# A change to a kernel

A Trainium2 kernel in raw Bass. Each change is traced through the code before it is run; then its result is given, and at the end why.

## The inputs

From the reference program:

~~~python
kernel_name = 'mk_early_fusion_d1_tok_img768_r4_f15a4a'
~~~

The reference program's inputs, by name, type and shape:

~~~text
x: float32 [64, 3, 224, 224]
txt: float32 [64, 128, 192]
L0_tok_ln_gamma: float32 [3840]
L0_tok_ln_beta: float32 [3840]
L0_tok_W: float32 [3840, 192]
L0_tok_b: float32 [192]
L0_attn_norm_scale: float32 [192]
L0_attn_norm_bias: float32 [192]
L0_attn_W_attn: float32 [192, 576]
L0_attn_b_attn: float32 [576]
L0_attn_W_proj: float32 [192, 192]
L0_attn_b_proj: float32 [192]
L0_attn_sinks: float32 [12]
L0_attn_rezero: float32 [1]
L0_ffn_slots: float32 [64, 192]
L0_ffn_scale: float32 [64]
L0_ffn_fc1_weight: float32 [64, 192, 768]
L0_ffn_fc1_bias: float32 [64, 768]
L0_ffn_fc2_weight: float32 [64, 768, 192]
L0_ffn_fc2_bias: float32 [64, 192]
L0_ffn_norm_weight: float32 [192]
~~~

## The kernel

This version passes the check below. Parts that the changes do not touch are left out, as marked.

~~~python
from contextlib import ExitStack
import concourse.bass as bass
from concourse import mybir
F32 = mybir.dt.float32
BF16 = mybir.dt.bfloat16
ACT = mybir.ActivationFunctionType
ALU = mybir.AluOpType
AX = mybir.AxisListType
B = 64
C = 3
IMG = 224
PATCH = 16
GRID = IMG // PATCH
D = 192
HALF = D // 2
TXT = 128
PATCHES = GRID * GRID
T = PATCHES + TXT
TILE = PATCHES // 2
KP = PATCH * PATCH * 5 * C
ROWS = C * (PATCH + 2)
WIN2 = 9
EPS = 1e-5
NH = 12
HD = D // NH
PAIR = HD // 2
PARTS = 3
K_PART = [0, 0, 0, 1, 1, 2]
Q_PART = [0, 1, 2, 0, 1, 0]
SLOTS = len(K_PART)
SINK_ROW = SLOTS * HD
MAX_ROW = SINK_ROW + PARTS
STACK = MAX_ROW + PARTS
KEYS = T + 1
KTILES = [(0, 128, 0), (128, 128, 127), (256, KEYS - 256, 255)]
QTILES = [(0, 68), (68, 128), (196, 128)]
TTILES = [(0, TILE), (TILE, TILE), (2 * TILE, TXT)]
GROUPS = [(TILE, 0, 2), (TXT, 2, 3)]
STRIP = 32
EMBED_AT = [0, 5, 1, 0, 2, 0, 0, 0, 1, 0, 0, 4,
            1, 1, 1, 1, 1, 0, 0, 0, 0, 0, 0, 0]
EXPC = 295
MASKED = -1e30
NS = 64
F = 768
FC = F // 128
SQ, SE = 2, 2
SC, BK4, BK5, BK6, BK7 = 0, 4, 5, 6, 7
def early_fusion_kernel(nc, x, txt, gamma, beta, W, bias, nscale, nbias, Wa, ba, Wproj, bp, sinks, rezero, slots, scale,
                        fc1, b1, fc2, b2, nw, ident_c, causal_c, cos_c, sin_c, mult_c, out):
    wscr = nc.dram_tensor("centred_weights", (KP, D), F32, kind="Internal").ap()
    himg = nc.dram_tensor("residual_image", (2 * B, TILE, D), F32, kind="Internal").ap()
    htxt = nc.dram_tensor("residual_text", (B, TXT, D), F32, kind="Internal").ap()
    cscr = nc.dram_tensor("combine_weights", (B, NS, T), F32, kind="Internal").ap()
    oscr = nc.dram_tensor("expert_outputs", (B, NS, D), F32, kind="Internal").ap()
    with ExitStack() as ctx:
        def sb(name, shape, dt=F32, c=ctx):
            return c.enter_context(nc.sbuf_tensor(name, shape, dt))
        ps = ctx.enter_context(nc.psum_tensor("ps", [128, 8, 512], F32))
        ident = sb("ident", [128, 128])
        y_all = sb("y_all", [HALF + 1, 2, NS, B])
        with ExitStack() as layers:
# ... lines 63 to 74 left out
            KN = KP // 128
            QROW = PATCH * 5 * C
            with ExitStack() as work:
                def tmp(name, shape, dt=F32):
                    return work.enter_context(nc.sbuf_tensor(name, shape, dt))
                def sem(name):
                    return work.enter_context(nc.semaphore(name))
# ... lines 82 to 103 left out
                def row(v):
                    return v.rearrange("(o d) -> o d", o=1)
                with nc.Block() as block:
                    @block.sync
                    def _(sp):
                        loads = [
                            (wn[:], W.rearrange("(p k) d -> p k d", k=KN)),
                            (gm[:], gamma.rearrange("(p k) -> p k", k=KN)),
                            (bt[:], beta.rearrange("(p k) -> p k", k=KN)),
                            (biasb[:], row(bias).broadcast_to((128, D))),
                            (wa[:], Wa.rearrange("(c p) n -> p c n", c=2)),
                            (bar[:], row(ba)),
                            (wp[0:HALF], Wproj.rearrange("(c p) n -> p c n", c=2)),
                            (wp[HALF:HALF + 1, 0, :], row(bp)),
                            (rz[:], row(rezero).broadcast_to((HALF + 1, 1))),
                            (nwb[:], row(nw).broadcast_to((128, D))),
                            (sl[:], slots),
                            (scl[:], scale.rearrange("(s o) -> s o", o=1)),
                            (sink_r[:], row(sinks)),
                            (ident[:], ident_c), (causal_f[:], causal_c),
                            (cos_t[:], cos_c), (sin_t[:], sin_c),
                        ]
                        for dst, src in loads:
                            sp.dma_start(dst, src).then_inc(loaded, 16)
                        for dst, src in ((ns, nscale), (nb, nbias)):
                            sp.dma_start(dst[:], src.rearrange("(c p) -> p c", c=2),
                                         allow_slow_non_contiguous=True).then_inc(loaded, 16)
                        sp.dma_start(window_w[:, :, D:D + 1], mult_c.unsqueeze(2), allow_slow_non_contiguous=True).then_inc(loaded, 16)
                        sp.wait_ge(loaded, 16 * 20)
                        sp.wait_ge(centred, 1)
                        sp.dma_start(wscr.rearrange("(p k) d -> p k d", k=KN), wn[:]).then_inc(stored, 16)
                        sp.wait_ge(stored, 16)
                        sp.wait_ge(zeroed, 2)
                        wv5 = wscr.rearrange("(r q s c) d -> s c r q d", r=PATCH, s=5, c=C)
                        n = 0
                        for s in range(5):
                            lo, hi = {3: (0, PATCH - 1), 4: (1, PATCH)}.get(s, (0, PATCH))
                            dr = {3: 1, 4: -1}.get(s, 0)
                            for c in range(C):
                                sp.dma_start(shifted[s][PATCH * c + lo:PATCH * c + hi], wv5[s, c, lo + dr:hi + dr]
                                             ).then_inc(shifts_in, 16)
                                n += 1
                        top = C * PATCH
                        sp.dma_start(shifted[3][top:top + C], wv5[3, :, 0]).then_inc(shifts_in, 16)
                        sp.dma_start(shifted[4][top + C:top + 2 * C], wv5[4, :, PATCH - 1]).then_inc(shifts_in, 16)
                        sp.wait_ge(shifts_in, 16 * (n + 2))
                        sp.wait_ge(window_sum, 1)
                        sp.dma_start(window_w[0:ROWS, :, 0:D], acc[:, 0:WIN2]).then_inc(placed, 16)
                        sp.dma_start(window_w[ROWS:2 * ROWS, :, 0:D], acc[:, WIN2:2 * WIN2]).then_inc(placed, 16)
                        sp.wait_ge(bias_rows, 1)
                        sp.dma_start(wqk[HALF:HALF + 1, 0], brow[:]).then_inc(placed, 16)
                        sp.dma_start(wv[HALF:HALF + 1, 0], bvrow[:]).then_inc(placed, 16)
                        sp.wait_ge(placed, 64)
                    @block.gpsimd
                    def _(pool):
                        pool.memset(wmean[:], 1.0 / KP)
                        pool.memset(half_c[:], 0.5)
                        for s in range(5):
                            pool.memset(shifted[s][:], 0.0)
                        pool.memset(acc[:], 0.0).then_inc(zeroed, 1)
                        pool.drain().then_inc(zeroed, 1)
                        pool.wait_ge(slot_sq, 1)
                        pool.tensor_tensor(sn[:], sn[:], half_c[:], ALU.pow).then_inc(slot_norm, 1)
                    @block.vector
                    def _(dve):
                        dve.wait_ge(loaded, 16 * 20)
                        dve.tensor_tensor_reduce(out=slsq[:], in0=sl[:], in1=sl[:], scale=1.0, scalar=0.0, op0=ALU.mult,
                                                 op1=ALU.add, accum_out=sn[:]).then_inc(slot_sq, 1)
                        dve.tensor_scalar(wp[:, 0, :], wp[:, 0, :], rz[:, 0:1], None, ALU.mult)
                        dve.tensor_scalar(wp[0:HALF, 1, :], wp[0:HALF, 1, :], rz[0:HALF, 0:1], None, ALU.mult)
                        dve.tensor_copy(ident_b[:], ident[:])
                        dve.tensor_copy(causal[:], causal_f[:])
                        dve.wait_ge(sums, 1)
                        dve.tensor_tensor(hb[:], ps[:, 0, 0:D], biasb[:], ALU.add)
                        dve.tensor_tensor(wn[:], wn[:], gm[:].unsqueeze(2).broadcast_to((128, KN, D)), ALU.mult
                                          ).then_inc(scaled, 1)
                        dve.wait_ge(slot_norm, 1)
                        dve.tensor_scalar(sn[:], sn[:], 1e-5, None, ALU.max)
                        dve.drain()
                        dve.reciprocal(sn[:], sn[:])
                        dve.drain()
                        dve.tensor_scalar(sl[:], sl[:], sn[:, 0:1], scl[:, 0:1], ALU.mult, ALU.mult).then_inc(slot_ready, 1)
                        dve.wait_ge(bias_mm, 1)
                        dve.tensor_tensor(bar[:, 0:512], ps[0:1, 2, :], bar[:, 0:512], ALU.add)
                        dve.tensor_tensor(bar[:, 512:3 * D], ps[0:1, 3, 0:3 * D - 512], bar[:, 512:3 * D], ALU.add)
                        for c in range(2):
                            dve.tensor_scalar(wa[:, c, :], wa[:, c, :], ns[:, c:c + 1], None, ALU.mult)
                        dve.drain()
                        for side in range(2):
                            k = 0.25 if side == 0 else 1.0
                            for e in range(2):
                                for c in range(2):
                                    src = wa[:, c, D * side:D * side + D].rearrange("p (h i e) -> p i h e", h=NH, e=2)[:, :, :, e]
                                    dve.tensor_scalar(wqk[0:HALF, c, 2 * side + e, :].rearrange("p (i h) -> p i h", h=NH),
                                                      src, k, None, ALU.mult)
                                src = bar[:, D * side:D * side + D].rearrange("p (h i e) -> p i h e", h=NH, e=2)[:, :, :, e]
                                dve.tensor_scalar(brow[:, 2 * side + e, :].rearrange("p (i h) -> p i h", h=NH), src, k, None,
                                                  ALU.mult)
                        dve.tensor_copy(wv[0:HALF], wa[:, :, 2 * D:3 * D])
                        dve.tensor_copy(bvrow[:], bar[:, 2 * D:3 * D])
                        dve.tensor_copy(sink_p[:, 0], sink_r[:])
                        dve.drain()
                        dve.tensor_tensor(sink_rest[:], sink_r[:], sink_p[:, 0], ALU.subtract)
                        dve.drain()
                        dve.tensor_copy(sink_p[:, 1], sink_rest[:])
                        dve.drain()
                        dve.tensor_tensor(sink_p[:, 2], sink_rest[:], sink_p[:, 1], ALU.subtract).then_inc(bias_rows, 1)
                        dve.wait_ge(sums, 2)
                        mean = ps[:, 1, 0:D].unsqueeze(1).broadcast_to((128, KN, D))
                        dve.tensor_tensor(wn[:], wn[:], mean, ALU.subtract).then_inc(centred, 1)
                        dve.wait_ge(slot_mm, 1)
                        dve.tensor_copy(slots_t[:], ps[0:HALF, 4, 0:2 * NS].rearrange("p (c s) -> p c s", c=2))
                        dve.wait_ge(shifts_in, 16 * 17)
                        for s, col in ((0, 1), (1, 0), (2, 2), (3, 1), (4, 1)):
                            dve.drain()
                            last = dve.tensor_tensor(acc[:, col:col + PATCH], acc[:, col:col + PATCH], shifted[s][:], ALU.add)
                        last.then_inc(window_sum, 1)
                    @block.tensor
                    def _(pe):
                        pe.wait_ge(loaded, 16 * 20)
                        pe.wait_ge(zeroed, 1)
                        for k in range(KN):
                            mm = pe.matmul(ps[:, 0, 0:D], bt[:, k:k + 1].broadcast_to((128, 128)), wn[:, k, :],
                                           start=(k == 0), stop=(k == KN - 1))
                        mm.then_inc(sums, 1)
                        for bank, lo, hi in ((2, 0, 512), (3, 512, 3 * D)):
                            for c in range(2):
                                mm = pe.matmul(ps[0:1, bank, 0:hi - lo], nb[:, c:c + 1], wa[:, c, lo:hi], start=(c == 0),
                                               stop=(c == 1))
                        mm.then_inc(bias_mm, 1)
                        pe.wait_ge(scaled, 1)
                        for k in range(KN):
                            mm = pe.matmul(ps[:, 1, 0:D], wmean[:], wn[:, k, :], start=(k == 0), stop=(k == KN - 1))
                        mm.then_inc(sums, 1)
                        pe.wait_ge(slot_ready, 1)
                        for c in range(2):
                            mm = pe.transpose(ps[0:HALF, 4, NS * c:NS * (c + 1)], sl[:, HALF * c:HALF * (c + 1)],
                                              ident[0:NS, 0:NS])
                        mm.then_inc(slot_mm, 1)
            with ExitStack() as work:
                def tmp(name, shape, dt=F32):
                    return work.enter_context(nc.sbuf_tensor(name, shape, dt))
# ... lines 246 to 284 left out
                class Signal:
                    def __init__(self, name, per):
                        self.sem, self.per = work.enter_context(nc.semaphore(name)), per
                    def wait(self, engine, batch, k=None, apart=False):
                        k = self.per if k is None else k
                        if isinstance(batch, int):
                            if batch < 0:
                                return
                            if batch >= B:
                                batch, k = B - 1, self.per
                        if apart:
                            engine.wait_ge(prepared, 1)
                        engine.wait_ge(self.sem, batch * self.per + k)
                x_in, txt_in, held, stack_in = Signal("x_in", 160), Signal("txt_in", 16), Signal("held", 16), Signal("stack_in", 16 * 24)
# ... lines 299 to 306 left out
                p1_ready, p2_ready = Signal("p1_ready", 2), Signal("p2_ready", 2)
                max_ready, mpart_ready, mt_ready, l_scaled, lmax_ready, c_ready, dmax_ready = Signal("max_ready", NH), Signal("mpart_ready", 2), [Signal(f"mt_ready{g}", 1) for g in range(2)], Signal("l_scaled", 1), Signal("lmax_ready", 1), Signal("c_ready", 1), Signal("dmax_ready", 1)
                dn_ready, dp_ready, stat_ready, ln1_ready, xhat_ready = Signal("dn_ready", 1), Signal("dp_ready", 1), Signal("stat_ready", 1), Signal("ln1_ready", 1), Signal("xhat_ready", 1)
                yn_ready, rope_ready, h1_ready, ln2_ready, z_ready = Signal("yn_ready", 3), Signal("rope_ready", 2), Signal("h1_ready", 1), Signal("ln2_ready", 1), Signal("z_ready", 1)
                rot_ready, rest_ready, p3_ready, rstd1_ready, rstd2_ready, beta_ready = Signal("rot_ready", 2), Signal("rest_ready", 2), Signal("p3_ready", 2), Signal("rstd1_ready", 1), Signal("rstd2_ready", 1), Signal("beta_ready", 1)
                prepared, sinks_in = work.enter_context(nc.semaphore("prepared")), work.enter_context(nc.semaphore("sinks_in"))
                with nc.Block() as block:
                    @block.vector
                    def _(dve):
                        for t in (*xw, *kst, *qst, *vaug, xt, yt, *h_new, mv1, mv2, negmax, zss, stat1):
                            dve.memset(t[:], 0.0)
                        dve.memset(neg_half[:], -0.5)
                        dve.memset(eps[:], EPS)
                        dve.memset(zero[:], 0.0)
                        dve.memset(per_strip[:], 1.0 / STRIP)
                        dve.memset(pos_half[:], 0.5)
                        dve.memset(neg_one[:], -1.0)
                        for t in (lmax, lsum, mrest, rstd2):
                            dve.memset(t[:], 1.0)
                        dve.drain()
                        for i in range(2):
                            dve.memset(kst[i][SINK_ROW:128, :, 0:KEYS], 1.0)
                            dve.memset(qst[i][SINK_ROW:MAX_ROW], 1.0)
                            dve.memset(vaug[i][:, :, :, HD:HD + 1], 1.0)
                        dve.memset(xt[HALF:HALF + 1, 0, 1:KEYS], 1.0)
                        dve.memset(yt[HALF:HALF + 1, 0], 1.0)
                        dve.memset(y_all[HALF:HALF + 1, 0], 1.0)
                        dve.drain()
                        for i in range(2):
                            last = dve.memset(kst[i][SINK_ROW:MAX_ROW], 0.0)
                        last.then_inc(prepared, 1)
                    @block.sync
                    def _(sp):
                        sp.wait_ge(prepared, 1)
                        for i in range(2):
                            sp.dma_start(kst[i][SINK_ROW:MAX_ROW, :, 0:1], sink_p[:],
                                         allow_slow_non_contiguous=True).then_inc(sinks_in, 16)
                        sp.wait_ge(sinks_in, 32)
                def run(step, engine):
                    for b in range(-3, 3):
                        step(b, b % 2)
                    with engine.Fori(3, B - 4, 2) as b:
                        step(b, 1)
                        step(b + 1, 0)
                    for b in (B - 3, B - 2, B - 1, B):
                        step(b, b % 2)
                def has(batch):
                    return not isinstance(batch, int) or 0 <= batch < B
                block = work.enter_context(nc.Block())
                @block.sync
                def _(sp):
                    def one(t):
                        return t if isinstance(t, slice) else bass.ds(t, 1)
                    def load_image(b, i):
# ... lines 361 to 372 left out
                    def store_maxima(b, i, g):
                        mt_ready[g].wait(sp, b)
                        max_in[g].wait(sp, b - 1)
                        st_mm.wait(sp, b - 2)
                        sp.dma_start(qst[i][MAX_ROW:STACK, NH // 2 * g:NH // 2 * (g + 1), :], mt[g][:]).then_inc(max_in[g].sem, 16)
                    def stack(b, i, p, side):
                        st, which = ((qst[i], Q_PART), (kst[i], K_PART))[side]
                        for slot in range(SLOTS):
                            if which[slot] == p:
                                for e in range(SE):
                                    r = HD * slot + PAIR * e
                                    dst = st[r:r + PAIR] if side == 0 else st[r:r + PAIR, :, 1:KEYS]
                                    sp.dma_start(dst, part[p][:, side, e, :]).then_inc(stack_in.sem, 16)
                    def step(b, i):
                        if has(b):
                            xhat_ready.wait(sp, b)
                            h1_ready.wait(sp, b - 1, apart=True)
                            sp.dma_start(h_held[:], h_new[i][:]).then_inc(held.sem, 16)
                        if has(b + 1):
                            stack_in.wait(sp, b)
# ... lines 393 to 398 left out
                        if has(b + 2):
                            held.wait(sp, b)
                            txt_in.wait(sp, b + 1)
                            xhat_ready.wait(sp, b)
                            sp.dma_start(h_new[i][:, 2, :], txt[one(b + 2)].rearrange("o t d -> (o t) d")).then_inc(txt_in.sem, 16)
                        if has(b + 1):
                            p2_ready.wait(sp, b + 1)
# ... lines 406 to 415 left out
                        if has(b - 1):
                            ct_ready.wait(sp, b - 1)
                            c_out.wait(sp, b - 2)
                            sp.dma_start(cscr[one(b - 1)].rearrange("o s t -> (o s) t"), comb[:]).then_inc(c_out.sem, 16)
                        if has(b):
                            h1_ready.wait(sp, b)
                            h_out.wait(sp, b - 1)
                            sp.dma_start(himg[bass.ds(2 * b, 2)].rearrange("k p d -> p k d"), h1[0:TILE, 0:2]).then_inc(h_out.sem, 16)
                            sp.dma_start(htxt[one(b)].rearrange("o p d -> (o p) d"), h1[:, 2]).then_inc(h_out.sem, 16)
                    run(step, sp)
                    c_out.wait(sp, B - 1)
# ... lines 427 to 429 left out
                    def embed(b, i, n):
                        if n == 0:
                            x_in.wait(pe, b)
                            h1_ready.wait(pe, b - 3)
                        half, q = divmod(n, WIN2)
                        lo = TILE * PATCH * half + q
                        mm = pe.matmul(ps[0:TILE, BK7, half * (D + 1):(half + 1) * (D + 1)],
                                       xw_flat[i][:, lo:lo + PATCH * (TILE - 1) + 1:PATCH], window_w[:, q, :],
                                       start=(q == 0), stop=(q == WIN2 - 1))
                        if n == 2 * WIN2 - 1:
                            mm.then_inc(embed_mm.sem, 1)
# ... lines 441 to 453 left out
                    def square_sums(b):
                        strips_ready.wait(pe, b)
                        for half in range(2):
                            col = 2 * (D + 1) + half
                            mm = pe.matmul(ps[0:TILE, BK7, col:col + 1], strips[:, TILE * half:TILE * (half + 1)],
                                           per_strip[:], start=True, stop=True)
                        mm.then_inc(squares_mm.sem, 1)
# ... lines 461 to 513 left out
                    def token_values(b, tiles):
                        for t in tiles:
                            k0, nk, _ = KTILES[t]
                            for c in range(2):
                                k = HALF + 1 - c
                                mm = pe.matmul(ps[0:nk, (BK6, BK6, BK4)[t], D * (t % 2):D * (t % 2) + D],
                                               xt[0:k, c, k0:k0 + nk], wv[0:k, c, :], start=(c == 0), stop=(c == 1))
                            if t == 2:
                                mm.then_inc(v_mm.sem, 1)
                    def turn(dst_banks, src, n_src=None):
                        for c in range(2):
                            for t, (t0, nt) in enumerate(TTILES):
                                mm = pe.transpose(ps[0:HALF, dst_banks[c], t0:t0 + nt],
                                                  src[0:nt, t, HALF * c:HALF * (c + 1)], ident[0:nt, 0:nt])
                        return mm
                    def maxima(b, g):
                        for q, (q0, nq) in enumerate(QTILES):
                            mm = pe.transpose(ps[0:PARTS * NH // 2, (BK6, BK5)[g], :].bitcast(BF16)[:, q0:q0 + nq],
                                              mpart[g][0:nq, q].rearrange("p a h -> p (a h)"), ident_b[0:nq, 0:nq])
                        mm.then_inc(mt_mm.sem, 1)
# ... lines 534 to 614 left out
                        def project(side, e):
                            if side == 0 and e == 0:
                                xt_ready.wait(pe, b + 2)
                            if e == 0:
                                exp_ready.wait(pe, b, NH - 1 + side)
                            for c in range(2):
                                k = HALF + 1 - c
                                mm = pe.matmul(ps[0:HALF, SC + 2 * side + e, 0:T], wqk[0:k, c, 2 * side + e, :],
                                               xt[0:k, c, 1:KEYS], start=(c == 0), stop=(c == 1))
                            if e == 1:
                                mm.then_inc(qk_mm.sem, 1)
# ... lines 626 to 659 left out
                    def fn(out_, in_, f, **kw):
                        return nc.scalar.activation(out_, in_, f, **kw)
                    def split(b, which, done):
                        src, dst, need = ((rot, part[0], rot_ready), (rest, part[1], rest_ready))[which]
                        for side in range(2):
                            need.wait(act, b, side + 1)
                            if side == 0:
                                stack_in.wait(act, b - 1)
                            fn(dst[:, side], src[:, side], ACT.Copy).then_inc(done.sem, 1)
# ... lines 669 to 753 left out
                    def heads_out(b, g):
                        pv_mm.wait(act, b, g + 1)
                        if g == 0:
                            yr_mm.wait(act, b - 1)
                        fn(yraw[:, g, :], ps[:, BK6, 0:T], ACT.Copy).then_inc(pv_ready.sem, 1)
                    run(step, act)
                @block.vector
                def _(dve):
                    def over(tile):
                        return [tile[0:n, a:z_] for n, a, z_ in GROUPS]
                    def norm_stats(src, bnt, mv):
                        for t, (_, nt) in enumerate(TTILES):
                            dve.bn_stats(bnt[0:nt, t, :], src[0:nt, t, :])
                        dve.drain()
                        for t, (_, nt) in enumerate(TTILES):
                            last = dve.bn_aggr(mv[0:nt, t, :], bnt[0:nt, t, :])
                        return last
                    def step(b, i):
                        moe, att, front = has(b - 1), has(b), has(b + 2)
                        for h in range(NH):
# ... lines 774 to 783 left out
                            if moe and h == 9:
                                l_scaled.wait(dve, b - 1)
                                for n, t0, t1 in GROUPS:
                                    last = dve.tensor_reduce(lmax[0:n, t0:t1], logit[0:n, t0:t1], AX.X, ALU.max, negate=True)
                                last.then_inc(lmax_ready.sem, 1)
                        if moe:
                            lt_mm.wait(dve, b - 1)
# ... lines 791 to 795 left out
                        if moe:
# ... lines 797 to 799 left out
                            for n, t0, t1 in GROUPS:
                                last = dve.tensor_tensor(lexp[0:n, t0:t1], lexp[0:n, t0:t1], lrec[0:n, t0:t1].unsqueeze(
                                    2).broadcast_to((n, t1 - t0, NS)), ALU.mult)
                            last.then_inc(c_ready.sem, 1)
                        if moe:
                            de_ready.wait(dve, b - 1)
# ... lines 806 to 808 left out
                        if front:
# ... lines 810 to 812 left out
                            dve.tensor_copy(stat1[:, 0:2], ps[0:TILE, BK7, 0:2 * (D + 1)].rearrange(
                                "p (k d) -> p k d", k=2)[:, :, D])
                            dve.tensor_copy(stat1[:, 2:4], ps[0:TILE, BK7, 2 * (D + 1):2 * (D + 1) + 2]).then_inc(stat_ready.sem, 1)
                        if front:
                            rstd1_ready.wait(dve, b + 2)
# ... lines 818 to 823 left out
                            rstd2_ready.wait(dve, b + 1)
                            norm_stats(h_new[i], bn, mv1).then_inc(ln1_ready.sem, 1)
                        if moe:
                            d_mm.wait(dve, b - 1)
                            for n, t0, t1 in GROUPS:
                                last = dve.tensor_tensor(disp[0:n, t0:t1], ps[0:n, BK4, NS * t0:NS * t1].rearrange(
                                    "p (t s) -> p t s", s=NS), alpha[0:n, t0:t1].unsqueeze(2).broadcast_to(
                                    (n, t1 - t0, NS)), ALU.mult)
                            last.then_inc(dp_ready.sem, 1)
                        if front:
                            rstd2_ready.wait(dve, b + 2)
                            xt_mm.wait(dve, b + 1)
                            for t, (_, nt) in enumerate(TTILES):
                                last = dve.tensor_scalar(xhat[0:nt, t], h_new[i][0:nt, t], mv1[0:nt, t, 0:1],
                                                         rstd2[0:nt, t:t + 1], ALU.subtract, ALU.mult)
                            last.then_inc(xhat_ready.sem, 1)
                        if att:
                            for t, (_, nt) in enumerate(TTILES):
# ... lines 842 to 848 left out
                        if front:
                            for side in range(2):
# ... lines 851 to 854 left out
                                for table, dst in ((cos_t, by_cos), (sin_t, by_sin)):
                                    last = dve.tensor_tensor(dst[:, side], ps[0:HALF, SC + 2 * side:SC + 2 * side + 2, 0:T],
                                                             table[:].unsqueeze(1).broadcast_to((HALF, SE, T)), ALU.mult)
                                last.then_inc(rope_ready.sem, 1)
                        if att:
                            proj_mm.wait(dve, b)
                            held.wait(dve, b)
                            h_out.wait(dve, b - 1)
                            dve.tensor_tensor(h1[0:TILE, 0:2], ps[0:TILE, BK5, 0:2 * D].rearrange("p (t d) -> p t d", t=2),
                                              h_held[0:TILE, 0:2], ALU.add)
                            dve.tensor_tensor(h1[:, 2], ps[:, BK7, 0:D], h_held[:, 2], ALU.add).then_inc(h1_ready.sem, 1)
                            beta_ready.wait(dve, b - 1, apart=True)
                            dve.drain()
                            norm_stats(h1, bn2, mv2).then_inc(ln2_ready.sem, 1)
                            dve.drain()
                            ym_mm.wait(dve, b - 1)
                            zs_ready.wait(dve, b - 1)
                            for t, (_, nt) in enumerate(TTILES):
                                last = dve.scalar_tensor_tensor(out=z[0:nt, t], in0=h1[0:nt, t], scalar=mv2[0:nt, t, 0:1],
                                                                in1=nwb[0:nt], op0=ALU.subtract, op1=ALU.mult)
                            last.then_inc(z_ready.sem, 1)
                    run(step, dve)
                @block.gpsimd
                def _(pool):
                    def power(dst, src, e):
                        pool.drain()
                        return pool.tensor_tensor(dst, src, e, ALU.pow)
# ... lines 882 to 952 left out
        with ExitStack() as work:
            def tiles(name, shape, n):
                return [work.enter_context(nc.sbuf_tensor(f"{name}{i}", shape, F32)) for i in range(n)]
            def sems(name, n):
                return [work.enter_context(nc.semaphore(f"{name}{i}")) for i in range(n)]
            RING = 8
            PAIRS = RING // 2
            w1, w2 = tiles("w1_", [HALF + 1, 2, F], RING), tiles("w2_", [128, FC, D], RING)
            act_t, pair_out = tiles("act_t", [128, FC, B], RING), tiles("pair_out", [2 * B, D], PAIRS)
            w_in, o_out = sems("w_in", RING), sems("o_out", PAIRS)
            up_mm, gelu_ready, down_mm, pair_ready = (work.enter_context(nc.semaphore(n)) for n in
                                                      ("up_mm", "gelu_ready", "down_mm", "pair_ready"))
            GROUP, BUFS = 4, 4
            SPAN = GROUP * BUFS
            h_i, h_t = tiles("h_i", [TILE, 2 * GROUP, D], BUFS), tiles("h_t", [TXT, GROUP, D], BUFS)
            cw, ow = tiles("cw", [NS, GROUP, T], BUFS), tiles("ow", [NS, GROUP, D], BUFS)
            b2_t = work.enter_context(nc.sbuf_tensor("b2_t", [NS, D], F32))
            in_sem, out_sem = sems("group_in", BUFS), sems("group_out", BUFS)
            b2_in, biased, mix_mm, summed = (work.enter_context(nc.semaphore(n)) for n in
                                             ("b2_in", "biased", "mix_mm", "summed"))
            block = work.enter_context(nc.Block())
            def one(s):
                return bass.ds(s, 1)
            def turns(engine, turn):
                turn(0, True)
                with engine.Fori(RING, NS - RING + 1, RING) as s:
                    turn(s, False)
            def spans(engine, span):
                span(0, True)
                with engine.Fori(SPAN, B - SPAN + 1, SPAN) as b:
                    span(b, False)
            @block.sync
            def _(sp):
                def load_slot(s, k):
                    sp.dma_start(w1[k][0:HALF], fc1[one(s)].rearrange("o (c p) f -> p (o c) f", c=2)).then_inc(w_in[k], 16)
                    sp.dma_start(w1[k][HALF:HALF + 1, 0, :], b1[one(s)]).then_inc(w_in[k], 16)
                    sp.dma_start(w2[k][:], fc2[one(s)].rearrange("o (c p) d -> p (o c) d", c=FC)).then_inc(w_in[k], 16)
                def store_pair(s, p):
                    sp.wait_ge(pair_ready, s // 2 + p + 1)
                    sp.dma_start(oscr[:, bass.ds(s + 2 * p, 2), :].rearrange("b o d -> o b d"), pair_out[p][:]
                                 ).then_inc(o_out[p], 16)
                def load_group(b, k):
                    sp.dma_start(h_i[k][:], himg[bass.ds(2 * b, 2 * GROUP)].rearrange("k p d -> p k d")).then_inc(in_sem[k], 16)
                    sp.dma_start(h_t[k][:], htxt[bass.ds(b, GROUP)].rearrange("k p d -> p k d")).then_inc(in_sem[k], 16)
                    sp.dma_start(cw[k][:], cscr[bass.ds(b, GROUP)].rearrange("k s t -> s k t")).then_inc(in_sem[k], 16)
                def load_outputs(b, k):
                    sp.dma_start(ow[k][:], oscr[bass.ds(b, GROUP)].rearrange("k s d -> s k d")).then_inc(in_sem[k], 16)
                for k in range(RING):
                    load_slot(k, k)
                sp.dma_start(b2_t[:], b2).then_inc(b2_in, 16)
                with sp.Fori(0, NS - 2 * RING + 1, RING) as s:
                    for p in range(PAIRS):
                        sp.wait_ge(down_mm, s // 2 + p + 1)
                        load_slot(s + RING + 2 * p, 2 * p)
                        load_slot(s + RING + 2 * p + 1, 2 * p + 1)
                        store_pair(s, p)
                for k in range(BUFS):
                    load_group(GROUP * k, k)
                for p in range(PAIRS):
                    store_pair(NS - RING, p)
                for p in range(PAIRS):
                    sp.wait_ge(o_out[p], 16 * (NS // RING))
                for k in range(BUFS):
                    load_outputs(GROUP * k, k)
                with sp.Fori(SPAN, B - SPAN + 1, SPAN) as b:
                    for k in range(BUFS):
                        sp.wait_ge(out_sem[k], 48 // SPAN * b)
                        load_group(b + GROUP * k, k)
                        load_outputs(b + GROUP * k, k)
            @block.tensor
            def _(pe):
                def down(s, p, first):
                    pe.wait_ge(gelu_ready, s + 2 * p + 2)
                    if not first:
                        pe.wait_ge(pair_ready, (s + 2 * p - RING + 2) // 2)
                    for f in range(FC):
                        for j in range(2):
                            mm = pe.matmul(ps[B * j:B * (j + 1), 4 + p, 0:D], act_t[2 * p + j][:, f, :],
                                           w2[2 * p + j][:, f, :], start=(f == 0), stop=(f == FC - 1),
                                           skip_group_check=True)
                    mm.then_inc(down_mm, 1)
                def turn(s, first):
                    for k in range(RING):
                        pe.wait_ge(w_in[k], 48 // RING * s + 48)
                        if not first or k >= 4:
                            pe.wait_ge(gelu_ready, s + k - 3)
                        for f in range(FC):
                            for c in range(2):
                                kk = HALF + 1 - c
                                mm = pe.matmul(ps[:, k % 4, B * f:B * (f + 1)], w1[k][0:kk, c, 128 * f:128 * (f + 1)],
                                               y_all[0:kk, c, one(s + k), :].rearrange("p o b -> p (o b)"),
                                               start=(c == 0), stop=(c == 1))
                        mm.then_inc(up_mm, 1)
                        if k % 2 == 1 and k > 1:
                            down(s, k // 2 - 1, first)
                        if k == 1 and not first:
                            pe.wait_ge(gelu_ready, s)
                            pe.wait_ge(pair_ready, (s - RING + 2) // 2)
                            down_last()
                def down_last():
                    p = PAIRS - 1
                    for f in range(FC):
                        for j in range(2):
                            mm = pe.matmul(ps[B * j:B * (j + 1), 4 + p, 0:D], act_t[2 * p + j][:, f, :],
                                           w2[2 * p + j][:, f, :], start=(f == 0), stop=(f == FC - 1),
                                           skip_group_check=True)
                    mm.then_inc(down_mm, 1)
                turns(pe, turn)
                pe.wait_ge(gelu_ready, NS)
                pe.wait_ge(pair_ready, NS // 2 - PAIRS)
                down_last()
                def span(b, first):
                    for k in range(BUFS):
                        pe.wait_ge(biased, b // GROUP + k + 1)
                        for n in range(GROUP):
                            if not (first and k == 0 and n < 2):
                                pe.wait_ge(summed, b + GROUP * k + n - 1)
                            bk = 2 * (n % 2)
                            for t, (t0, nt) in enumerate(TTILES):
                                mm = pe.matmul(ps[0:nt, bk + t // 2, D * (t % 2):D * (t % 2) + D],
                                               cw[k][:, n, t0:t0 + nt], ow[k][:, n, :], start=True, stop=True)
                            mm.then_inc(mix_mm, 1)
                spans(pe, span)
            @block.scalar
            def _(act):
                def turn(s, first):
                    for k in range(RING):
                        act.wait_ge(up_mm, s + k + 1)
                        if k % 2 == 0 and not first:
                            act.wait_ge(down_mm, (s + k - RING + 2) // 2)
                        nc.scalar.activation(act_t[k][:].rearrange("p f b -> p (f b)"), ps[:, k % 4, 0:FC * B], ACT.Gelu
                                             ).then_inc(gelu_ready, 1)
                turns(act, turn)
                def span(b, first):
                    for k in range(BUFS):
                        act.wait_ge(summed, b + GROUP * (k + 1))
                        bg = b + GROUP * k
                        act.dma_start(out[bass.ds(bg, GROUP), PATCHES:T].rearrange("k p d -> p k d"), h_t[k][:]
                                      ).then_inc(out_sem[k], 16)
                        for t in range(2):
                            act.dma_start(out[bass.ds(bg, GROUP), TILE * t:TILE * (t + 1)].rearrange("k p d -> p k d"),
                                          h_i[k][:, t:2 * GROUP:2]).then_inc(out_sem[k], 16)
                spans(act, span)
                for k in range(BUFS):
                    act.wait_ge(out_sem[k], 48 // SPAN * B)
            @block.vector
            def _(dve):
                def turn(s, first):
                    for p in range(PAIRS):
                        dve.wait_ge(down_mm, s // 2 + p + 1)
                        if not first:
                            dve.wait_ge(o_out[p], 16 // RING * s)
                        dve.tensor_copy(pair_out[p][:], ps[:, 4 + p, 0:D]).then_inc(pair_ready, 1)
                turns(dve, turn)
                def span(b, first):
                    for k in range(BUFS):
                        dve.wait_ge(in_sem[k], 64 // SPAN * b + 64)
                        dve.tensor_tensor(ow[k][:], ow[k][:], b2_t[:].unsqueeze(1).broadcast_to((NS, GROUP, D)), ALU.add
                                          ).then_inc(biased, 1)
                        for n in range(GROUP):
                            dve.wait_ge(mix_mm, b + GROUP * k + n + 1)
                            bk = 2 * (n % 2)
                            dve.tensor_tensor(h_i[k][:, 2 * n:2 * n + 2], ps[0:TILE, bk, 0:2 * D].rearrange(
                                "p (t d) -> p t d", t=2), h_i[k][:, 2 * n:2 * n + 2], ALU.add)
                            dve.tensor_tensor(h_t[k][:, n], ps[:, bk + 1, 0:D], h_t[k][:, n], ALU.add).then_inc(summed, 1)
                dve.wait_ge(b2_in, 16)
                spans(dve, span)
_INS = ['x', 'txt', 'L0_tok_ln_gamma', 'L0_tok_ln_beta', 'L0_tok_W', 'L0_tok_b', 'L0_attn_norm_scale',
        'L0_attn_norm_bias', 'L0_attn_W_attn', 'L0_attn_b_attn', 'L0_attn_W_proj', 'L0_attn_b_proj', 'L0_attn_sinks',
        'L0_attn_rezero', 'L0_ffn_slots', 'L0_ffn_scale', 'L0_ffn_fc1_weight', 'L0_ffn_fc1_bias', 'L0_ffn_fc2_weight',
        'L0_ffn_fc2_bias', 'L0_ffn_norm_weight']
def _constants():
    import numpy as np
    half = np.arange(PAIR, dtype=np.float32) * 2 / np.float32(HD)
    freqs = (np.float32(1.0) / np.power(np.float32(10000.0), half)).astype(np.float32)
# ... lines 1128 to 1142 left out
def kernel(**inputs):
# ... lines 1144 to 1148 left out
    for name, a in [(n, inputs[n]) for n in _INS] + list(_constants().items()):
        a = _np.ascontiguousarray(a)
        arrays[f"in_{name}_dram"] = a
        args.append(nc.dram_tensor(f"in_{name}_dram", a.shape, mybir.dt.from_np(a.dtype), kind="ExternalInput").ap())
    args.append(nc.dram_tensor("out_0_dram", (B, T, D), F32, kind="ExternalOutput").ap())
# ... lines 1154 to 1157 left out
~~~

## The check

Each version is built for the chip and then run in the instruction-level simulator with its race detector on. The run must end, and the outputs must be finite and agree with the reference within bounds. A version can fail by a data race, a semaphore race, a deadlock, NaN or inf, wrong values, a read of memory that it has not written, or a refusal by the build. The simulator fills memory that was never written with NaN and refuses most reads of bytes that still belong to an earlier tile.

## Change 1, to the kernel above

~~~diff
--- before.py
+++ after.py
@@ -313,7 +313,12 @@
                 with nc.Block() as block:
                     @block.vector
                     def _(dve):
-                        for t in (*xw, *kst, *qst, *vaug, xt, yt, *h_new, mv1, mv2, negmax, zss, stat1):
+                        for i in range(2):
+                            dve.memset(kst[i][SINK_ROW:128], 1.0)
+                            dve.memset(kst[i][0:SINK_ROW, :, KEYS:3 * 128], 0.0)
+                            dve.memset(kst[i][0:SINK_ROW, :, 0:1], 0.0)
+                            dve.memset(vaug[i][:], 0.0)
+                        for t in (xw[0], xt, *h_new, mv1, mv2, negmax, zss, stat1):
                             dve.memset(t[:], 0.0)
                         dve.memset(neg_half[:], -0.5)
                         dve.memset(eps[:], EPS)
@@ -325,16 +330,17 @@
                             dve.memset(t[:], 1.0)
                         dve.drain()
                         for i in range(2):
-                            dve.memset(kst[i][SINK_ROW:128, :, 0:KEYS], 1.0)
-                            dve.memset(qst[i][SINK_ROW:MAX_ROW], 1.0)
                             dve.memset(vaug[i][:, :, :, HD:HD + 1], 1.0)
+                            dve.memset(kst[i][SINK_ROW:MAX_ROW], 0.0)
                         dve.memset(xt[HALF:HALF + 1, 0, 1:KEYS], 1.0)
-                        dve.memset(yt[HALF:HALF + 1, 0], 1.0)
-                        dve.memset(y_all[HALF:HALF + 1, 0], 1.0)
-                        dve.drain()
+                        dve.drain().then_inc(prepared, 1)
+                    @block.gpsimd
+                    def _(pool):
+                        pool.memset(xw[1][:], 0.0)
                         for i in range(2):
-                            last = dve.memset(kst[i][SINK_ROW:MAX_ROW], 0.0)
-                        last.then_inc(prepared, 1)
+                            pool.memset(qst[i][SINK_ROW:128], 1.0)
+                        pool.memset(yt[HALF:HALF + 1, 0], 1.0)
+                        pool.memset(y_all[HALF:HALF + 1, 0], 1.0)
                     @block.sync
                     def _(sp):
                         sp.wait_ge(prepared, 1)
@@ -966,10 +972,8 @@
             SPAN = GROUP * BUFS
             h_i, h_t = tiles("h_i", [TILE, 2 * GROUP, D], BUFS), tiles("h_t", [TXT, GROUP, D], BUFS)
             cw, ow = tiles("cw", [NS, GROUP, T], BUFS), tiles("ow", [NS, GROUP, D], BUFS)
-            b2_t = work.enter_context(nc.sbuf_tensor("b2_t", [NS, D], F32))
             in_sem, out_sem = sems("group_in", BUFS), sems("group_out", BUFS)
-            b2_in, biased, mix_mm, summed = (work.enter_context(nc.semaphore(n)) for n in
-                                             ("b2_in", "biased", "mix_mm", "summed"))
+            mix_mm, summed = (work.enter_context(nc.semaphore(n)) for n in ("mix_mm", "summed"))
             block = work.enter_context(nc.Block())
             def one(s):
                 return bass.ds(s, 1)
@@ -986,6 +990,7 @@
                 def load_slot(s, k):
                     sp.dma_start(w1[k][0:HALF], fc1[one(s)].rearrange("o (c p) f -> p (o c) f", c=2)).then_inc(w_in[k], 16)
                     sp.dma_start(w1[k][HALF:HALF + 1, 0, :], b1[one(s)]).then_inc(w_in[k], 16)
+                    sp.dma_start(w1[k][HALF:HALF + 1, 1, 0:D], b2[one(s)]).then_inc(w_in[k], 16)
                     sp.dma_start(w2[k][:], fc2[one(s)].rearrange("o (c p) d -> p (o c) d", c=FC)).then_inc(w_in[k], 16)
                 def store_pair(s, p):
                     sp.wait_ge(pair_ready, s // 2 + p + 1)
@@ -999,7 +1004,6 @@
                     sp.dma_start(ow[k][:], oscr[bass.ds(b, GROUP)].rearrange("k s d -> s k d")).then_inc(in_sem[k], 16)
                 for k in range(RING):
                     load_slot(k, k)
-                sp.dma_start(b2_t[:], b2).then_inc(b2_in, 16)
                 with sp.Fori(0, NS - 2 * RING + 1, RING) as s:
                     for p in range(PAIRS):
                         sp.wait_ge(down_mm, s // 2 + p + 1)
@@ -1021,19 +1025,19 @@
                         load_outputs(b + GROUP * k, k)
             @block.tensor
             def _(pe):
-                def down(s, p, first):
-                    pe.wait_ge(gelu_ready, s + 2 * p + 2)
-                    if not first:
-                        pe.wait_ge(pair_ready, (s + 2 * p - RING + 2) // 2)
+                def down(p):
                     for f in range(FC):
                         for j in range(2):
-                            mm = pe.matmul(ps[B * j:B * (j + 1), 4 + p, 0:D], act_t[2 * p + j][:, f, :],
-                                           w2[2 * p + j][:, f, :], start=(f == 0), stop=(f == FC - 1),
-                                           skip_group_check=True)
+                            pe.matmul(ps[B * j:B * (j + 1), 4 + p, 0:D], act_t[2 * p + j][:, f, :],
+                                      w2[2 * p + j][:, f, :], start=(f == 0), stop=False, skip_group_check=True)
+                    for j in range(2):
+                        mm = pe.matmul(ps[B * j:B * (j + 1), 4 + p, 0:D], y_all[HALF:HALF + 1, 0, 0, :],
+                                       w1[2 * p + j][HALF:HALF + 1, 1, 0:D], start=False, stop=True,
+                                       skip_group_check=True)
                     mm.then_inc(down_mm, 1)
                 def turn(s, first):
                     for k in range(RING):
-                        pe.wait_ge(w_in[k], 48 // RING * s + 48)
+                        pe.wait_ge(w_in[k], 64 // RING * s + 64)
                         if not first or k >= 4:
                             pe.wait_ge(gelu_ready, s + k - 3)
                         for f in range(FC):
@@ -1043,27 +1047,18 @@
                                                y_all[0:kk, c, one(s + k), :].rearrange("p o b -> p (o b)"),
                                                start=(c == 0), stop=(c == 1))
                         mm.then_inc(up_mm, 1)
-                        if k % 2 == 1 and k > 1:
-                            down(s, k // 2 - 1, first)
-                        if k == 1 and not first:
-                            pe.wait_ge(gelu_ready, s)
-                            pe.wait_ge(pair_ready, (s - RING + 2) // 2)
-                            down_last()
-                def down_last():
-                    p = PAIRS - 1
-                    for f in range(FC):
-                        for j in range(2):
-                            mm = pe.matmul(ps[B * j:B * (j + 1), 4 + p, 0:D], act_t[2 * p + j][:, f, :],
-                                           w2[2 * p + j][:, f, :], start=(f == 0), stop=(f == FC - 1),
-                                           skip_group_check=True)
-                    mm.then_inc(down_mm, 1)
+                        if k % 2 == 1 and not (first and k == 1):
+                            pe.wait_ge(gelu_ready, s + k - 1)
+                            if not first:
+                                pe.wait_ge(pair_ready, (s + k - RING + (1 if k == 1 else -1)) // 2)
+                            down((k // 2 - 1) % PAIRS)
                 turns(pe, turn)
                 pe.wait_ge(gelu_ready, NS)
                 pe.wait_ge(pair_ready, NS // 2 - PAIRS)
-                down_last()
+                down(PAIRS - 1)
                 def span(b, first):
                     for k in range(BUFS):
-                        pe.wait_ge(biased, b // GROUP + k + 1)
+                        pe.wait_ge(in_sem[k], 64 // SPAN * b + 64)
                         for n in range(GROUP):
                             if not (first and k == 0 and n < 2):
                                 pe.wait_ge(summed, b + GROUP * k + n - 1)
@@ -1107,15 +1102,12 @@
                 def span(b, first):
                     for k in range(BUFS):
                         dve.wait_ge(in_sem[k], 64 // SPAN * b + 64)
-                        dve.tensor_tensor(ow[k][:], ow[k][:], b2_t[:].unsqueeze(1).broadcast_to((NS, GROUP, D)), ALU.add
-                                          ).then_inc(biased, 1)
                         for n in range(GROUP):
                             dve.wait_ge(mix_mm, b + GROUP * k + n + 1)
                             bk = 2 * (n % 2)
                             dve.tensor_tensor(h_i[k][:, 2 * n:2 * n + 2], ps[0:TILE, bk, 0:2 * D].rearrange(
                                 "p (t d) -> p t d", t=2), h_i[k][:, 2 * n:2 * n + 2], ALU.add)
                             dve.tensor_tensor(h_t[k][:, n], ps[:, bk + 1, 0:D], h_t[k][:, n], ALU.add).then_inc(summed, 1)
-                dve.wait_ge(b2_in, 16)
                 spans(dve, span)
 _INS = ['x', 'txt', 'L0_tok_ln_gamma', 'L0_tok_ln_beta', 'L0_tok_W', 'L0_tok_b', 'L0_attn_norm_scale',
         'L0_attn_norm_bias', 'L0_attn_W_attn', 'L0_attn_b_attn', 'L0_attn_W_proj', 'L0_attn_b_proj', 'L0_attn_sinks',
~~~

### Trace

**1. The diff, hunk by hunk.**
- Hunk 1: the whole-tile zeroing of `xw[1]`, `kst`, `qst` and `yt` leaves the DVE. Partial memsets of `kst[i]` are added: rows 96:128 get 1.0, and rows 0:96 get 0.0 in column 0 and in columns 325:384.
- Hunk 2: the second DVE phase is regrouped and `prepared` moves onto a drain. A new `@block.gpsimd` section sets `xw[1]`, `qst[i][96:128]`, and row 96 of `yt` and `y_all`.
- Hunk 3: `b2_t`, `b2_in` and `biased` are removed.
- Hunk 4: `load_slot` gains a DMA of `b2[s]` into `w1[k][96:97, 1, 0:192]`, counted on `w_in[k]`.
- Hunk 5: the `b2_t` load is removed.
- Hunk 6: `down(p)` gains two K=1 bias matmuls into bank `4 + p`. The `w_in` wait becomes `64 // RING * s + 64`.
- Hunk 7: the waits before `down` are merged, `down_last` is removed, and the PE span waits on `in_sem[k]`.
- Hunk 8: the DVE bias add and the `b2_in` wait are removed.

**2. Coverage of `kst`.** SINK_ROW = 6·16 = 96, MAX_ROW = 99, STACK = 102 and KEYS = 325. `stack` writes `st[r:r + PAIR, :, 1:KEYS]` for r = 0 to 88, which fills rows 0:96, columns 1:325. The new memsets fill column 0, columns 325:384 and rows 96:128, so every byte up to column 384 has a writer. The three first-phase `kst` regions are disjoint. The overwrite `kst[i][96:99] = 0` follows `dve.drain()`, and the sink DMA into column 0 waits on `prepared`, now incremented by a drain. One value changes: rows 99:128, columns 325:384 now hold 1.0 where they held 0.0. `KTILES` ends at key 325. The readers `scores` and `scores_t` are left out, and so is the declared width of `kst`.

**3. Coverage of `qst` and `yt`.** For `qst`, `stack` writes `st[r:r + PAIR]` whole over rows 0:96, and the Pool memset writes rows 96:128. Rows 99:102 hold 1.0 until `store_maxima` overwrites them, where they held 0.0 before. Whether a matmul reads those rows before the maxima arrive is decided in `scores`, which is left out. Rows 102:128 lie past STACK. For `yt`, rows 0:96 and row 96 of chunk 1 lose their zeroing. The printed matmuls on `xt` use `k = HALF + 1 - c`, which skips row 96 of chunk 1. The writer and reader of `yt` are left out.

**4. The Pool section.** All operands are in SBUF and start at partition 0 or 96, so GpSimd may write them. The five memsets touch disjoint tiles, so no Pool instruction reads another's output, and no DVE or SP instruction in this block touches those tiles. The section increments nothing, so `prepared` does not cover it. Its readers sit in the next `nc.Block()` or later. The other DVE memsets had `prepared` as a possible link, so they prove nothing about that boundary. The printed code shows one more crossing: `window_w` and `wqk` are finished in the previous block, and the PE reads them in the block after this one with no semaphore from that previous block, whose semaphores are closed; but SP waited for both there, and the PE waits on `x_in` first, so `x_in` is a possible link here too. Ordering at block exit likely exists, and the Pool memsets rest on it.

**5. `w_in` counts.** Each `load_slot` now posts 4·16 = 64. At s = 0 the wait is 64, at s = 8 it is 8·8 + 64 = 128, and at s = 56 it is 448 + 64 = 512, which equals 8 loads of 64. The next load of slot k is issued only after `down_mm`, which follows the PE wait on the same slot, so two generations never share a count. The new DMA writes row 96 of chunk 1, a region the other two `w1` DMAs do not name.

**6. `w1` lifetime.** `down(p)` now reads `w1[2p + j]`. The reload is gated by `sp.wait_ge(down_mm, s // 2 + p + 1)`. The increments arrive in pair order: k = 3, 5, 7 of turn 0 give values 1 to 3 for p = 0 to 2, and k = 1 of turn 8 gives value 4 for p = 3, since (0 − 1) % 4 = 3. The increment sits on the last bias matmul. The Trainium skill, "TensorE: Matmul & The Clock Gate", states that matmuls start and end in program order, so that increment covers every read of the pair. The delayed `down(3)` at k = 1 still finds the old slots 6 and 7, because their reload waits for it.

**7. Merged waits.** For `gelu_ready`, `s + k - 1` gives s at k = 1 (old value s), s + 2 at k = 3 (old `s + 2p + 2` with p = 0) and s + 6 at k = 7 (p = 2). For `pair_ready` at s = 8: k = 1 gives (8 + 1 − 8 + 1)//2 = 1, as before; k = 3 gives (3 − 1)//2 = 1, as before; k = 7 gives 3, as before. At s = 56, k = 1 gives 25 and k = 7 gives 27, both equal to the old formula. Bank 7 at s = 16, k = 1 needs copy number 4 finished and waits for 5. The final `down(3)` keeps its waits of 64 and 28. No wait value has moved.

**8. The bias matmuls.** `y_all[96:97, 0, 0, :]` is [1, 64] and holds ones from the memset of row 96, chunk 0. `w1[..][96:97, 1, 0:D]` is [1, 192]. Both start at partition 96 and are fp32, and the output is [64, 192] at partition 0 or 64. The two groups use different quadrants, so neither `start` clears the other's bits, and `start=False` adds b2[s] to each batch row. The old code added `b2_t` per slot to `ow` before mixing, which is the same sum.

**9. Is a row tile at partition 96 safe in this bank?** The same TensorE chapter allows tile rows at 0, 32, 64 and 96, though it also notes a quadrant-3 bug in its XBUS table, which concerns column groups. Every other printed matmul starts its operands at partition 0, so a refusal by the builder is possible but is not shown by any printed line. The Trainium skill, "PSUM — Partial Sum Buffer", warns that different row tiles must not write one bank at the same time, and measures this for row tiles of one tiling mode. The bias matmul for j = 0 follows, with no semaphore, the K=128 matmul for j = 0 two instructions earlier, in the same bank and quadrants. That earlier matmul occupies rows 0:128, which include rows 96:128, so the two share array rows and are not disjoint row tiles. The two bias matmuls share one row tile and differ in column tile, which is allowed.

**10. The span.** `in_sem[k]` receives 3·16 from `load_group` and 16 from `load_outputs`. The PE wait is 64 at b = 0, 128 at b = 16 and 256 at b = 48, the full count each time. The reload of `ow[k]` and `cw[k]` waits on `out_sem[k]`, which follows `summed`, then `mix_mm`. `biased` and `b2_in` lose all their increments and waits together.

**11. Forecast.** No printed line forces a fault: counts, coverage and lifetimes all close. The remaining risks, in the order they would be met, are a build refusal of the partition-96 matmul, a bank-conflict report on it, and a wrong value from the ones in `qst` rows 99:102. The riskiest new access is the bias matmul reading `w1[2 * p + j][HALF:HALF + 1, 1, 0:D]`, closed by `pe.wait_ge(w_in[k], 64 // RING * s + 64)` before it and `sp.wait_ge(down_mm, s // 2 + p + 1)` after it. The version is expected to pass.

Verdict before the run: it passes the check (chance of passing: 57 in 100).

### Result

The version failed with a data race.

~~~text
RaceCondition: Serialization hazard (Pool instruction with Q7 core 6 writing SBUF partitions 96-111 then Pool instruction with Q7 core 0 writing SBUF partitions 96-111): the earlier instruction is Pool instruction #15 and engine Pool is only synchronized with Pool instructions through #14 when the current instruction issues; two Q7 cores both reading, or both writing, the same 16 SBUF partitions at the same time can corrupt data and hang the Pool engine (seen on trn2 hardware). Make the Pool engine wait for the earlier instruction's completion before it issues the current one.
Earlier instruction:
I-300 :  PL Memset out=[dt.float32@xw1_set:[[3136, 108], [1, 3136]]] mode=Const constant=0 
Current instruction:
I-301 :  PL Memset out=[dt.bfloat16@qst0_set+373248:[[3888, 32], [1, 3888]]] mode=Const constant=16256 
~~~

## Trying a fix

In the message, Pool instruction #15 (I-300) is `pool.memset(xw[1][:], 0.0)`: 108 partitions from 0, so Q7 core 6 writes partitions 96 onward, in its block 96-111. I-301 is `pool.memset(qst[i][SINK_ROW:128], 1.0)` with i = 0: 32 partitions from 96. Cores are counted from the operand's start partition, so core 0 writes 96-111 there. Pool is synchronized only through #14 when I-301 issues; core 0 may start it while core 6 still writes. Step 4 looked for shared tiles, whereas this hazard concerns shared partitions. The new `@block.gpsimd` order set it off. A completion wait is needed between the two. One is enough: the remaining memsets all start at 96 and give each partition block to the same core.

~~~diff
--- before.py
+++ after.py
@@ -311,4 +311,5 @@
                 rot_ready, rest_ready, p3_ready, rstd1_ready, rstd2_ready, beta_ready = Signal("rot_ready", 2), Signal("rest_ready", 2), Signal("p3_ready", 2), Signal("rstd1_ready", 1), Signal("rstd2_ready", 1), Signal("beta_ready", 1)
                 prepared, sinks_in = work.enter_context(nc.semaphore("prepared")), work.enter_context(nc.semaphore("sinks_in"))
+                window_zeroed = work.enter_context(nc.semaphore("window_zeroed"))
                 with nc.Block() as block:
                     @block.vector
@@ -337,5 +338,6 @@
                     @block.gpsimd
                     def _(pool):
-                        pool.memset(xw[1][:], 0.0)
+                        pool.memset(xw[1][:], 0.0).then_inc(window_zeroed, 1)
+                        pool.wait_ge(window_zeroed, 1)
                         for i in range(2):
                             pool.memset(qst[i][SINK_ROW:128], 1.0)
~~~

The increment fires when all eight cores have finished `xw[1]`, and Pool waits for that count of 1 before the first `qst` memset, so core 0 cannot meet core 6. One fresh semaphore is added, incremented once and awaited once; running out of semaphores is unlikely. What remains are faults the early stop may have hidden: the K=1 matmuls at partition 96, the ones in `qst` rows 99:102, and the crossing into the next block. Passing is more likely than not. Chance of passing: 73 in 100.

The patched version passed the check.

The run confirms the wait between `xw[1]` and the first `qst` memset as a cure; the patched version was not run on a chip. All of the change stays. Only the overlap of the `xw[1]` memset with the later Pool memsets is given up. The risks that the forecast kept did not fail the check. No other pair of memsets in the new Pool section needs a wait of its own.

## Why change 1 failed

The rule comes from the message: two Q7 cores must not both read, or both write, the same 16 partitions at once, even in different tiles. The Trainium skill, "GPSIMD Engine Reference", agrees that consecutive Pool instructions are no barrier between cores. Before the change the DVE did these memsets, and the Pool memsets of the earlier block cover whole tiles, likely all from partition 0. The message reports corruption and hangs seen on trn2, so the overlap is a hazard on the chip too.

The trace in hindsight. Step 4 went wrong in resting on a sentence that is true but not enough: "The five memsets touch disjoint tiles, so no Pool instruction reads another's output". It tested only for shared bytes and read-after-write. It even recorded that the operands "start at partition 0 or 96", and did not ask which core serves partitions from 96 in each case. The height of `xw` is not declared in print, but `window_w[ROWS:2 * ROWS]` with ROWS = 54 points to 108 partitions, past 96. Step 11's "No printed line forces a fault" repeats the miss, since the reported pair is two printed lines of the new section.

Step 9 says every other printed matmul starts its operands at partition 0; that holds for the inputs only. The risks ranked in step 11, the partition-96 bias matmul and the ones in `qst` rows 99:102, both stand in the patched version, so the check did not fault them; that settles nothing about the chip.

To carry over. When a change puts compute instructions on GpSimd, list the partition range and start partition of each operand, not just the tiles, and compare every two instructions, consecutive or not. Where both read, or both write, overlapping ranges and the starts differ, as with a whole tile followed by a slice from partition 96, look for a drain or a wait between them.
